# A change to a kernel

A Trainium2 kernel in raw Bass. Each change is traced through the code before it is run; then its result is given, and at the end why.

## The inputs

From the reference program:

~~~python
kernel_name = 'mk_seq_postln_d1_jaxref_r8_af33ec'
_drawn_inputs = setup_inputs
def setup_inputs(seed: int=0):
    np.random.seed(seed)
    _w = jnp.asarray
    def _L0_attn_setup():
        import jax, jax.numpy as jnp
        import numpy as np
        B, S, D = (4, 512, 128)
        key = jax.random.key(seed)
        ks = jax.random.split(key, 7)
        scale = 1.0 / np.sqrt(D)
        return {'x': jax.random.normal(ks[0], (B, S, D), dtype=jnp.float32), 'W_in': jax.random.normal(ks[1], (D, D), dtype=jnp.float32) * scale, 'W_select': jax.random.normal(ks[2], (D, D), dtype=jnp.float32) * scale, 'W_gate': jax.random.normal(ks[3], (D, D), dtype=jnp.float32) * scale, 'W_out': jax.random.normal(ks[4], (D, D), dtype=jnp.float32) * scale, 'W_delta': jax.random.normal(ks[5], (D, D), dtype=jnp.float32) * scale, 'log_a': jax.random.normal(ks[6], (D,), dtype=jnp.float32) * 0.1}
    _L0_attn_in = _L0_attn_setup()
    def _L0_ffn_setup():
        import jax, jax.numpy as jnp
        import numpy as np
        TOPK = 8
        BN_EPS = 1e-05
        key = jax.random.key(seed)
        ks = jax.random.split(key, 5)
        b, n, d = (2, 128, 128)
        h, nk, kd = (8, 32, 128)
        ne = nk * nk
        scale = 0.02
        return {'inputs': jax.random.normal(ks[0], (b, n, d), jnp.float32), 'gamma': jnp.ones((d,), jnp.float32), 'beta': jnp.zeros((d,), jnp.float32), 'w_q': jax.random.normal(ks[1], (2 * h * kd, d), jnp.float32) * scale, 'keys': jax.random.normal(ks[2], (h, nk, 2, kd), jnp.float32) * scale, 'key_in': jax.random.normal(ks[3], (ne, d), jnp.float32) * scale, 'key_out': jax.random.normal(ks[4], (ne, d), jnp.float32) * scale}
    _L0_ffn_in = _L0_ffn_setup()
    _d = {'L0_attn_x': _L0_attn_in['x'], 'L0_attn_W_in': _L0_attn_in['W_in'], 'L0_attn_W_select': _L0_attn_in['W_select'], 'L0_attn_W_gate': _L0_attn_in['W_gate'], 'L0_attn_W_out': _L0_attn_in['W_out'], 'L0_attn_W_delta': _L0_attn_in['W_delta'], 'L0_attn_log_a': _L0_attn_in['log_a'], 'L0_ffn_gamma': _L0_ffn_in['gamma'], 'L0_ffn_beta': _L0_ffn_in['beta'], 'L0_ffn_w_q': _L0_ffn_in['w_q'], 'L0_ffn_keys': _L0_ffn_in['keys'], 'L0_ffn_key_in': _L0_ffn_in['key_in'], 'L0_ffn_key_out': _L0_ffn_in['key_out']}
    _x0 = _d['L0_attn_x']
    _d['L0_attn_x'] = jax.random.normal(jax.random.fold_in(jax.random.key(seed), 1), (4, 1024, 128), dtype=_x0.dtype)
    del _x0
    return _d
def setup_inputs(seed=0):
    import zlib
    import numpy as np
    out = dict(_drawn_inputs(seed))
    spreads = {'L0_ffn_gamma': (1.0, 0.6), 'L0_ffn_beta': (0.0, 0.8)}
    factors = {'L0_attn_log_a': 7.388,
     'L0_ffn_w_q': 8.0,
     'L0_ffn_keys': 8.0,
     'L0_ffn_key_in': 8.0,
     'L0_ffn_key_out': 8.0}
    for name, (base, spread) in spreads.items():
        noise = np.random.default_rng([zlib.crc32(name.encode()), seed]).standard_normal(out[name].shape)
        drawn = base * np.exp(spread * noise) if base else spread * noise
        out[name] = jnp.asarray(drawn.astype(out[name].dtype))
    for name, factor in factors.items():
        out[name] = (out[name] * factor).astype(out[name].dtype)
    return out
~~~

## The kernel

This version passes the check below. Parts that the changes do not touch are left out, as marked.

~~~python
from contextlib import ExitStack
import concourse.bass as bass
from concourse import mybir
ALU = mybir.AluOpType
ACT = mybir.ActivationFunctionType
AX_X = mybir.AxisListType.X
F32 = mybir.dt.float32
F16 = mybir.dt.float16
U16 = mybir.dt.uint16
U32 = mybir.dt.uint32
I32 = mybir.dt.int32
P = 128
LN_EPS = 1e-5
BN_EPS = 1e-5
W_SCALE = 2.0 ** 14
REPLACED = -3.0e38
CODE_BASE = 128
def seqffn_kernel(nc, x, w_in, w_select, w_gate, w_out, w_delta, log_a, gamma, beta, w_q, keys,
                  key_in, key_out, out):
    B, S, D = x.shape
    H, NK, _, KD = keys.shape
    NE = NK * NK
    TOPK = 8
    T = B * S // P
    CH = 4
    CW = CH * P
    NCH = T // CH
    GR = 4
    NG = NCH // GR
    ROW_CH = S // CW
    ROWS = 2 * H
    NCAND = 20
    SL = H * TOPK
    JL, JH = 4, NK // 4
    assert D == P and KD == P and NK == 32 and H == 8 and NE == JH * P and GR % ROW_CH == 0
    x_v = x.rearrange("b (n p) d -> p (b n) d", p=P)
    out_v = out.rearrange("b (n p) d -> p (b n) d", p=P)
    with ExitStack() as ctx:
        def sb(name, shape, dt=F32):
            return ctx.enter_context(nc.sbuf_tensor(name, shape, dt))
# ... lines 41 to 47 left out
        iota_i = sb("iota_i", [P, 2, NK, 2], I32)
        iota = sb("iota", [P, 2, NK, 2], F16)
        eps = sb("eps", [P, 1])
# ... lines 51 to 53 left out
        nat = sb("nat", [P, 17, P])
        trn = sb("trn", [P, 17, P])
        ko = sb("ko", [P, JH, P])
        msim = sb("msim", [P, ROWS * NK])
        stage = sb("stage", [P, (GR * CH + ROWS) * P])
        xs = stage[:, 0:GR * CW].rearrange("p (k t d) -> p k t d", k=GR, t=CH)
        wq = stage[:, GR * CW:].rearrange("p (r d) -> p r d", r=ROWS)
        arena = sb("arena", [P, 27648])
        xT, absd, ex1, lnd, relu, sp, decay, tin, sel, gate, states, outg = (
            arena[:, i * GR * CW:(i + 1) * GR * CW].rearrange("p (k w) -> p k w", k=GR) for i in range(12))
        st1 = sb("st1", [P, T, 6])
# ... lines 65 to 71 stand in the diff
        bsc = sb("bsc", [P, 2])
        RH = 2 * H
        xn = sb("xn", [P, 2, P])
        sims = sb("sims", [P, 2, ROWS, NK])
        vals = sb("vals", [P, 2, RH, TOPK])
        idx = sb("idx", [P, 2, RH, TOPK], U32)
        ixf = sb("ixf", [P, RH, TOPK])
        iyf = sb("iyf", [P, RH, TOPK])
        cand = sb("cand", [P, RH, NCAND])
        code = sb("code", [P, RH, NCAND])
        top = sb("top", [P, RH, TOPK])
        dif = sb("dif", [P, RH, NCAND])
        ex = sb("ex", [P, RH * NCAND])
        marked = sb("marked", [P, RH, NCAND])
# ... lines 86 to 91 left out
        codes = sb("codes", [P, 2, 2 * SL], U16)
        lists = sb("lists", [P, 4, 2 * SL], F16)
        listsT = sb("listsT", [P, 4, P], F16)
        HW = P // 2 * NK
        assert stage.shape[1] == NK * P
        pev = tuple(x.rearrange("p (j t) -> p j t", j=NK) for x in (arena[:, 0:NK * P], stage[:, :]))
        gl = arena[:, 4096:8192].rearrange("p (j w) -> p j w", j=JH)
        pt = arena[:, 8192:12288].rearrange("p (j w) -> p j w", j=JH)
        gl_last = arena[:, 12288 + 3 * HW:12288 + 5 * HW].rearrange("p (j w) -> p j w", j=JH)
        hots = arena[:, 12288:12288 + 7 * HW].bitcast(F16)
        hoty = hots[:, 0:2 * HW].rearrange("p (t k s) -> p t k s", k=NK, s=2)
        hotx = hots[:, 2 * HW:6 * HW].rearrange("p (b t k s) -> p b t k s", b=2, k=NK, s=2)
        hotw = hots[:, 6 * HW:14 * HW].rearrange("p (b w t k s) -> p b w t k s", b=2, w=2, k=NK, s=2)
# ... lines 105 to 110 left out
        words16 = words[:, :, :, :].rearrange("p w h c -> p w (h c)").bitcast(U16).rearrange(
            "p w (c s) -> p w c s", s=2)
        picked16 = picked[:, :, :, :].rearrange("p w h k -> p w (h k)").bitcast(U16).rearrange(
# ... lines 114 to 116 left out
            "p (k s) -> p s k", s=2)
        b_xT, b_delta, b_in, b_sel, b_gate = bank(0), (bank(1), bank(2)), bank(3), bank(4), bank(5)
        b_y1 = (bank(6), bank(7))
        b_w, b_m = (bank(7), bank(6), bank(0), bank(1), bank(2)), bank(0)
        b_x1T = tuple(bank(1 + i) for i in range(GR))
        b_sim, b_y2 = (bank(4), bank(5)), bank(6)
        b_g = (bank(6), bank(7))
        b_lists = bank(7)[:, 0:256].bitcast(F16)
        names = """passed iota_done ld_w ld_wout ld_keys ld_rest ld_x ld_x0 ld_x1 ld_x2 ld_x3 c_ident c_iota c_misc
            w_trn w_evac m_mm m_evac c_cols c_nega
            xT_mm xT_evac z_delta z_in z_sel z_gate abs_done relu_done e_done ln_done sp_raw sp_done decay_done
# ... lines 128 to 134 stand in the diff
        s = {n: sem(n) for n in names}
        W_GROUPS = ((0, 4), (4, 5), (5, 9), (9, 13), (13, 17))
        block = ctx.enter_context(nc.Block())
        def wait(eng, name, value):
            if isinstance(value, int) and value <= 0:
                return
            eng.wait_ge(s[name], value)
        def hold(eng, name, value):
            wait(eng, name, value)
            if not isinstance(value, int):
                eng.sem_inc(s["passed"], 1)
        @block.sync
        def _(sp_eng):
# ... lines 148 to 156 left out
            for k in range(B):
                n = T // B
# ... lines 159 to 164 left out
            for jl in range(JL):
                for dst, src in ((nat[32 * jl:32 * jl + 32, 9:17, :], key_in), (ko[32 * jl:32 * jl + 32, :, :], key_out)):
                    sp_eng.dma_start(dst, src.rearrange("(i l h) d -> l i h d", l=JL, h=JH)[jl]).then_inc(s["ld_keys"], 16)
            sp_eng.dma_start(wq[:, :, :], w_q.rearrange("(r k) d -> k r d", k=P)).then_inc(s["ld_keys"], 16)
            last = NCH - 1
            def relayout(q):
                hold(sp_eng, "p_evac", q * 8 + 8)
                if q is last:
                    sp_eng.wait_ge(s["a_last"], JH)
                else:
                    wait(sp_eng, "a_done", q * JH)
                for b in range(2):
                    for e in range(2):
                        c, rows = 2 * b + e, slice(64 * e + 32 * b, 64 * e + 32 * b + 32)
                        for jl in range(JL):
                            sp_eng.dma_start(pt[32 * jl:32 * jl + 32, :, c * P:(c + 1) * P],
                                             pev[b][rows, jl * JH:(jl + 1) * JH, :]).then_inc(s["relaid"], 16)
            def store(q):
                wait(sp_eng, "out_done", q + 1)
                sp_eng.dma_start(out_v[:, bass.ds(q * CH, CH), :], outb[:, :, :]).then_inc(s["stored"], 16)
            relayout(0)
            with sp_eng.Fori(1, last) as q:
                relayout(q)
                store(q - 1)
            relayout(last)
            store(last - 1)
            store(last)
            sp_eng.wait_ge(s["stored"], 16 * NCH)
        @block.gpsimd
# ... lines 194 to 201 stand in the diff
                                   pattern=[[-1, P]], channel_multiplier=1).then_inc(s["c_ident"], 1)
            pool.iota(iota_i[:, 0], pattern=[[NK, NK], [0, 2]], base=0, channel_multiplier=0)
            pool.iota(iota_i[:, 1], pattern=[[1, NK], [0, 2]], base=0, channel_multiplier=0).then_inc(s["c_iota"], 1)
            def update(g, k):
                c = g * GR + k
                wait(pool, "tin_done", c + 1)
                wait(pool, "sel_done", c + 1)
                pool.tensor_tensor(tin[:, k], tin[:, k], sel[:, k], ALU.mult).then_inc(s["upd_done"], 1)
            def gate_out(g, k):
                c = g * GR + k
                wait(pool, "scan_done", c + 1)
                wait(pool, "gate_done", c + 1)
                wait(pool, "y1_mm", c + 1 - GR)
                pool.tensor_tensor(outg[:, k], states[:, k], gate[:, k], ALU.mult).then_inc(s["gated"], 1)
# ... lines 216 to 227 left out
            with pool.Fori(1, NG) as g:
                x1_back(g)
            def low_part(m, par, hf):
# ... lines 231 to 234 left out
                pool.tensor_tensor(
                    hotw[:, par, 1, g, :, :], hoty[:, g, :, :],
                    w_lo.unsqueeze(2).to_broadcast([P, 32, NK, 2]), ALU.mult).then_inc(s["hotlo_done"], 1)
            def candidate_sums(m):
                wait(pool, "vals_done", m * 2 + 2)
                wait(pool, "marked_done", m)
                vx, vy = vals[:, 0], vals[:, 1]
                pool.tensor_tensor(cand[:, :, 0:8], vx[:, :, 0:1].to_broadcast([P, RH, 8]), vy, ALU.add)
                pool.tensor_tensor(cand[:, :, 8:12], vx[:, :, 1:2].to_broadcast([P, RH, 4]), vy[:, :, 0:4], ALU.add)
                pool.tensor_tensor(cand[:, :, 12:16].rearrange("p h (a b) -> p h a b", a=2),
                                   vx[:, :, 2:4].unsqueeze(3).to_broadcast([P, RH, 2, 2]),
                                   vy[:, :, 0:2].unsqueeze(2).to_broadcast([P, RH, 2, 2]), ALU.add)
                pool.tensor_tensor(cand[:, :, 16:20], vx[:, :, 4:8], vy[:, :, 0:1].to_broadcast([P, RH, 4]),
                                   ALU.add).then_inc(s["cand_done"], 1)
                wait(pool, "cand_done", m + 1)
# ... lines 250 to 256 stand in the diff
                pool.tensor_copy(lists[:, 2, :], flat).then_inc(s["whi_done"], 1)
                wait(pool, "whi_done", m + 1)
                pool.tensor_tensor(lists[:, 3, :], flat, lists[:, 2, :], ALU.subtract).then_inc(s["wlo_done"], 1)
            def candidate_codes(m):
                hold(pool, "idx_done", m * 2 + 2)
                pool.tensor_copy(iyf[:, :, :], idx[:, 1])
                pool.tensor_scalar(ixf[:, :, :], idx[:, 0], float(CODE_BASE), float(NK), ALU.add, ALU.mult).then_inc(
                    s["ixf_done"], 1)
                wait(pool, "ixf_done", m + 1)
                wait(pool, "hi_done", m)
                iy = iyf[:, :, :]
                pool.tensor_tensor(code[:, :, 0:8], ixf[:, :, 0:1].to_broadcast([P, RH, 8]), iy, ALU.add)
                pool.tensor_tensor(code[:, :, 8:12], ixf[:, :, 1:2].to_broadcast([P, RH, 4]), iy[:, :, 0:4], ALU.add)
                pool.tensor_tensor(code[:, :, 12:16].rearrange("p h (a b) -> p h a b", a=2),
                                   ixf[:, :, 2:4].unsqueeze(3).to_broadcast([P, RH, 2, 2]),
                                   iy[:, :, 0:2].unsqueeze(2).to_broadcast([P, RH, 2, 2]), ALU.add)
                pool.tensor_tensor(code[:, :, 16:20], ixf[:, :, 4:8], iy[:, :, 0:1].to_broadcast([P, RH, 4]),
                                   ALU.add).then_inc(s["code_done"], 1)
            def weigh(q, jhs):
                wait(pool, "relaid", q * 256 + 256)
                for jh in jhs:
                    wait(pool, "gelu_done", q * JH + (jh + 1))
                    by_token = gl[:, jh].rearrange("p (n c) -> p n c", c=4)
                    pool.tensor_tensor(by_token, pt[:, jh].rearrange("p (c n) -> p n c", c=4), by_token,
                                       ALU.mult).then_inc(s["a_done"], 1)
            def quad(q, before, before2):
                candidate_sums(q * 2)
                candidate_codes(q * 2)
# ... lines 285 to 290 stand in the diff
                if before2:
                    weigh(q - 2, range(JH // 2, JH))
                candidate_sums(q * 2 + 1)
# ... lines 294 to 299 stand in the diff
            with pool.Fori(2, NCH) as q:
                quad(q, True, True)
            low_part(T // 2 - 1, 1, 0)
            low_part(T // 2 - 1, 1, 1)
        @block.scalar
        def _(act):
            act.dma_start(cols[:, 0:1], log_a.rearrange("(d o) -> d o", o=1)).then_inc(s["ld_rest"], 16)
            act.dma_start(cols[:, 1:2], gamma.rearrange("(d o) -> d o", o=1)).then_inc(s["ld_rest"], 16)
            act.dma_start(cols[:, 2:3], beta.rearrange("(d o) -> d o", o=1)).then_inc(s["ld_rest"], 16)
            act.dma_start(nat[:, 4, :], w_out).then_inc(s["ld_wout"], 16)
            def weights_out(g):
                lo, hi = W_GROUPS[g]
                act.wait_ge(s["w_trn"], g + 1)
                act.activation(trn[:, lo:hi, :], b_w[g][:, 0:(hi - lo) * P], ACT.Copy).then_inc(s["w_evac"], 1)
            weights_out(0)
# ... lines 315 to 318 left out
            def group(g):
# ... lines 320 to 322 left out
                    wait(act, "e_done", c + 1 - GR)
                    act.activation(absd[:, k], b_delta[k % 2], ACT.Abs).then_inc(s["abs_done"], 1)
                    wait(act, "z_in", c + 1)
                    wait(act, "scan_done", c + 1 - GR)
                    act.activation(tin[:, k], b_in, ACT.Tanh).then_inc(s["tin_done"], 1)
                    wait(act, "abs_done", c + 1)
                    wait(act, "ln_done", c + 1 - GR)
                    act.activation(ex1[:, k], absd[:, k], ACT.Exp, scale=-1.0).then_inc(s["e_done"], 1)
                for k in range(GR):
                    c = g * GR + k
# ... lines 333 to 338 stand in the diff
                    wait(act, "upd_done", c + 1 - GR)
                    act.activation(sel[:, k], b_sel, ACT.Sigmoid).then_inc(s["sel_done"], 1)
                    wait(act, "z_gate", c + 1)
                    wait(act, "gated", c + 1 - GR)
                    act.activation(gate[:, k], b_gate, ACT.Sigmoid).then_inc(s["gate_done"], 1)
                for k in range(GR):
                    c = g * GR + k
                    wait(act, "sp_done", c + 1)
                    wait(act, "scan_done", c + 1 - GR)
                    act.activation(decay[:, k], sp[:, k], ACT.Exp, scale=neg_a[:, 0:1]).then_inc(s["decay_done"], 1)
# ... lines 349 to 356 stand in the diff
            act.wait_ge(s["c_misc"], 1)
            act.activation(rstd1[:, :], mv1[:, :, 1], ACT.Sqrt, bias=eps[:, 0:1]).then_inc(s["sd1"], 1)
            act.wait_ge(s["m_mm"], 1)
            act.activation(msim[:, :], b_m, ACT.Copy).then_inc(s["m_evac"], 1)
            def x1T_out(g):
                for k in range(GR):
                    wait(act, "x1T_mm", g * GR + (k + 1))
                    act.activation(x1T[:, bass.ds(g * (GR * CW) + k * CW, CW)], b_x1T[k], ACT.Copy).then_inc(
                        s["x1T_evac"], 1)
            x1T_out(0)
            with act.Fori(1, NG) as g:
                x1T_out(g)
            act.wait_ge(s["bmv_done"], 1)
            act.activation(bsd[:, :], bmv[:, 1:2], ACT.Sqrt, bias=eps[:, 0:1]).then_inc(s["bsd_done"], 1)
            act.wait_ge(s["bsc_done"], 1)
            act.wait_ge(s["x1T_evac"], NCH)
            def normed(m):
                wait(act, "sim_mm", m * 2)
                for t in range(2):
                    last = act.activation(xn[:, t], x1T[:, bass.ds(m * (2 * P) + t * P, P)], ACT.Identity,
                                          bias=bsc[:, 1:2], scale=bsc[:, 0:1])
                    last.then_inc(s["xn_done"], 1)
            def sims_out(m):
                for t in range(2):
                    wait(act, "sim_mm", m * 2 + (t + 1))
                    wait(act, "idx_done", m * 2 - 1 + t)
                    act.activation(sims[:, t].rearrange("p r k -> p (r k)"), b_sim[t], ACT.Copy).then_inc(
                        s["sims_ready"], 1)
            def exps(m):
                wait(act, "dif_done", m + 1)
                wait(act, "lo_done", m)
                act.activation(ex[:, :], dif[:, :, :].rearrange("p h c -> p (h c)"), ACT.Exp).then_inc(s["ex_done"], 1)
                wait(act, "ex_done", m + 1)
                wait(act, "picked_done", m)
                act.activation(words16[:, :, :, 0], ex16, ACT.Copy).then_inc(s["lo_done"], 1)
            def convert(m):
                wait(act, "codes_done", m + 1)
                wait(act, "lists_mm", m)
                act.activation(lists[:, 0:2, :], codes[:, :, :], ACT.Copy).then_inc(s["conv_done"], 1)
            def lists_out(m):
                wait(act, "lists_mm", m + 1)
                wait(act, "hot_done", m * 2)
                wait(act, "hotlo_done", m * 2)
                act.activation(listsT[:, :, :].rearrange("p f t -> p (f t)"), b_lists, ACT.Copy).then_inc(s["lists_evac"], 1)
            def p_out(q, pair, hf):
                wait(act, "p_mm", q * 4 + (2 * pair + hf + 1))
                if pair == 0 and hf == 0:
                    wait(act, "relaid", q * 256)
                for b in range(2):
# ... lines 406 to 415 stand in the diff
                wait(act, "mv2_done", q + 1)
                wait(act, "nmr2_done", q)
                wait(act, "out_done", q)
                act.activation(rstd2[:, :], mv2[:, :, 1], ACT.Sqrt, bias=eps[:, 0:1]).then_inc(s["sd2"], 1)
            def norm_out(q):
                wait(act, "nmr2_done", q + 1)
                wait(act, "stored", q * 16)
                for t in range(CH):
# ... lines 424 to 430 stand in the diff
                if before2:
                    gelus(q - 2)
                exps(q * 2)
# ... lines 434 to 467 stand in the diff
            norm_out(NCH - 1)
        @block.vector
        def _(dve):
            dve.wait_ge(s["c_iota"], 1)
            dve.tensor_copy(iota[:, :, :, :], iota_i[:, :, :, :]).then_inc(s["iota_done"], 1)
            def evac_x(g, k):
                c = g * GR + k
                wait(dve, "xT_mm", c + 1)
                wait(dve, "z_gate", c + 1 - GR)
                dve.tensor_copy(xT[:, k], b_xT).then_inc(s["xT_evac"], 1)
# ... lines 478 to 490 left out
            def scan(g, k):
# ... lines 492 to 496 left out
                dve.tensor_tensor_scan(states[:, k], decay[:, k], tin[:, k],
                                       0.0 if k % ROW_CH == 0 else states[:, k - 1, CW - 1:CW],
                                       ALU.mult, ALU.add).then_inc(s["scan_done"], 1)
# ... lines 500 to 528 left out
            dve.wait_ge(s["st1_done"], T)
# ... lines 530 to 533 left out
            dve.tensor_scalar(mv1[:, :, 0], mv1[:, :, 0], 0.5, None, ALU.mult).then_inc(s["mv1_done"], 1)
            dve.scalar_tensor_tensor(out=mv1[:, :, 1], in0=mv1[:, :, 1], scalar=0.25, in1=mv1[:, :, 1],
                                     op0=ALU.mult, op1=ALU.mult).then_inc(s["mv1_done"], 1)
            dve.wait_ge(s["mv1_done"], 5)
            dve.scalar_tensor_tensor(out=mv1[:, :, 1], in0=rstd1[:, :], scalar=1.0 / D, in1=mv1[:, :, 1],
                                     op0=ALU.mult, op1=ALU.add).then_inc(s["mv1_done"], 1)
# ... lines 540 to 542 left out
            def norm_x1(g, k):
                wait(dve, "x1T_mm", g * GR + (k + 1 - GR))
                wait(dve, "x1_copy", g * GR + (k + 1 - GR))
                for t in range(CH):
                    n = g * (GR * CH) + (k * CH + t)
                    last = dve.tensor_scalar(xs[:, k, t:t + 1, :], x1[:, bass.ds(n, 1), :], mv1[:, bass.ds(n, 1), 0],
                                             rstd1[:, bass.ds(n, 1)], ALU.subtract, ALU.mult)
# ... lines 550 to 561 left out
            with dve.Fori(1, NG) as g:
                norm_group(g)
            dve.wait_ge(s["bst_done"], NCH)
# ... lines 565 to 568 left out
            dve.tensor_tensor(bsc[:, 0:1], bsd[:, :], cols[:, 1:2], ALU.mult).then_inc(s["bsc_half"], 1)
            dve.wait_ge(s["bsc_half"], 1)
            dve.tensor_tensor(bsd[:, :], bsc[:, 0:1], bmv[:, 0:1], ALU.mult).then_inc(s["bsc_mu"], 1)
# ... lines 572 to 575 left out
            def spread(f, hf):
                v = listsT[:, f, 64 * hf:64 * hf + 64].rearrange("p (g s) -> p g s", s=2)
                return v.unsqueeze(2).to_broadcast([P, 32, NK, 2])
            def hot_y(m, hf):
                wait(dve, "lists_evac", m + 1)
                wait(dve, "hotlo_done", m * 2 - 1 + hf)
                dve.tensor_tensor(hoty[:, hot_slice(hf)], iota[:, 1].unsqueeze(1).to_broadcast([P, 32, NK, 2]),
                                  spread(1, hf), ALU.is_equal).then_inc(s["hoty_done"], 1)
            def hot_x(m, par, hf):
                wait(dve, "p_mm", m * 2 - 3 + hf)
                dve.tensor_tensor(hotx[:, par, hot_slice(hf)], iota[:, 0].unsqueeze(1).to_broadcast([P, 32, NK, 2]),
                                  spread(0, hf), ALU.is_equal)
            def hot_w(m, par, hf):
# ... lines 589 to 595 stand in the diff
                        p, h = r // H, r % H
                        last = dve.max(vals[:, p, t * H + h, :], sims[:, t, r, :])
                    last.then_inc(s["vals_done"], 1)
                wait(dve, "code_done", m)
                for t in range(2):
                    hold(dve, "vals_done", m * 2 + (t + 1))
                    for r in range(ROWS):
                        p, h = r // H, r % H
                        last = dve.max_index(idx[:, p, t * H + h, :], vals[:, p, t * H + h, :], sims[:, t, r, :])
                    last.then_inc(s["idx_done"], 1)
                if hot_before:
                    hot_y(m - 1, 0)
                    hot_x(m - 1, hot_par, 0)
                hold(dve, "cand_done", m + 1)
                for r in range(RH):
                    last = dve.max(top[:, r, :], cand[:, r, :])
                last.then_inc(s["top_done"], 1)
                if hot_before:
                    hot_w(m - 1, hot_par, 0)
                    hot_y(m - 1, 1)
                hold(dve, "top_done", m + 1)
                for r in range(RH):
                    last = dve.match_replace(marked[:, r, :], top[:, r, :], cand[:, r, :], REPLACED)
                last.then_inc(s["marked_done"], 1)
                if hot_before:
# ... lines 621 to 653 stand in the diff
                wait(dve, "wlo_done", m)
                dve.scalar_tensor_tensor(out=wk[:, :, :], in0=exk[:, :, :], scalar=W_SCALE,
                                         in1=zinv[:, :].unsqueeze(2).to_broadcast([P, RH, TOPK]), op0=ALU.mult,
                                         op1=ALU.mult).then_inc(s["wk_done"], 1)
            def residual(q, y2=b_y2):
                wait(dve, "out_done", q)
                wait(dve, "y2_mm", q + 1)
                dve.tensor_tensor(zf[:, :, :], y2.rearrange("p (t d) -> p t d", t=CH), x1[:, bass.ds(q * CH, CH), :],
                                  ALU.add).then_inc(s["zf_done"], 1)
                wait(dve, "zf_done", q + 1)
                for t in range(CH):
                    last = dve.bn_stats(st2[:, t, :], zf[:, t, :])
                last.then_inc(s["st2_done"], 1)
                hold(dve, "st2_done", q + 1)
                for t in range(CH):
                    last = dve.bn_aggr(mv2[:, t, :], st2[:, t, :])
                last.then_inc(s["mv2_done"], 1)
            def scales(q):
                wait(dve, "sd2", q + 1)
                dve.reciprocal(rstd2[:, :], rstd2[:, :]).then_inc(s["rstd2_done"], 1)
# ... lines 674 to 691 stand in the diff
                by_token = gl[:, jh].rearrange("p (n c) -> p n c", c=4)
                dve.tensor_tensor(by_token, pt[:, jh].rearrange("p (c n) -> p n c", c=4), by_token,
                                  ALU.mult).then_inc(s["a_last"], 1)
            dve.wait_ge(s["relaid"], 256 * NCH)
            dve.wait_ge(s["gelu_done"], JH * NCH)
            for t in range(CH):
                at = slice(t * P, (t + 1) * P)
                by_token = gl_last[:, :, at].rearrange("p j (n c) -> p j n c", c=4)
                dve.tensor_tensor(by_token, pt.rearrange("p j (c t n) -> p j t n c", c=4, t=CH)[:, :, t], by_token,
                                  ALU.mult).then_inc(s["tile_done"], 1)
            residual(NCH - 2)
            scales(NCH - 2)
            residual(NCH - 1, psum[:, 0:512])
            scales(NCH - 1)
        @block.tensor
        def _(pe):
# ... lines 708 to 718 left out
            def project(g, k, which):
                c = g * GR + k
                wait(pe, "xT_evac", c + 1)
                for n in which:
                    to, done, used, uses = (
                        (b_delta[k % 2], "z_delta", "relu_done", c - 1), (b_in, "z_in", "tin_done", c),
                        (b_sel, "z_sel", "sel_done", c), (b_gate, "z_gate", "gate_done", c))[n]
                    wait(pe, used, uses)
                    pe.matmul(to, trn[:, n, :], xT[:, k], start=True, stop=True).then_inc(s[done], 1)
            def project_out(g, k):
                c = g * GR + k
                wait(pe, "gated", c + 1)
                wait(pe, "x1_sum", c - 1)
                for t in range(CH):
                    last = pe.matmul(b_y1[k % 2][:, t * P:(t + 1) * P], outg[:, k, t * P:(t + 1) * P], trn[:, 4, :],
                                     start=True, stop=True)
                last.then_inc(s["y1_mm"], 1)
            pe.wait_ge(s["c_ident"], 2)
            turn_x(0, 0)
            pe.wait_ge(s["ld_w"], 64)
            weights(0)
            pe.wait_ge(s["w_evac"], 1)
            for g in range(NG):
                for k in range(GR):
# ... lines 743 to 758 stand in the diff
                weights(g)
            for k in range(GR):
                project_out(NG - 1, k)
            pe.wait_ge(s["w_evac"], 5)
            for r in range(ROWS):
                p, h = r // H, r % H
                last = pe.matmul(b_m[:, r * NK:(r + 1) * NK], wq[:, r, :],
                                 trn[:, 5 + 2 * (h // 4) + p, (h % 4) * NK:(h % 4 + 1) * NK], start=True, stop=True)
            last.then_inc(s["m_mm"], 1)
            def turn_x1(g):
# ... lines 769 to 775 left out
            with pe.Fori(1, NG) as g:
                turn_x1(g)
            pe.wait_ge(s["m_evac"], 1)
            pe.wait_ge(s["x1T_evac"], NCH)
            def scores(m):
                for t in range(2):
                    wait(pe, "xn_done", m * 2 + (t + 1))
                    wait(pe, "sims_ready", m * 2 - 1 + t)
                    pe.matmul(b_sim[t], xn[:, t], msim[:, :], start=True, stop=True).then_inc(s["sim_mm"], 1)
            def lists_turned(m):
                wait(pe, "conv_done", m + 1)
                wait(pe, "wlo_done", m + 1)
                wait(pe, "lists_evac", m)
# ... lines 789 to 791 left out
            def scatter(m, par, hf):
                wait(pe, "p_evac", m * 4 + 2 * hf)
                wait(pe, "hot_done", m * 2 + (hf + 1))
                hold(pe, "hotlo_done", m * 2 + (hf + 1))
                for k in range(16):
                    for e in range(2):
                        two = slice(32 * hf + 2 * k, 32 * hf + 2 * k + 2)
                        for tile in range(2):
                            rows = slice(64 * tile, 64 * tile + 64)
                            at = 1024 * tile + 2 * NK * k
                            for part in range(2):
                                last = pe.matmul(psum[64 * e:64 * e + 64, at:at + 2 * NK],
                                                 hotx[rows, par, two, :, e].rearrange("p b i -> p (b i)"),
# ... lines 805 to 816 stand in the diff
                              x1T[:, bass.ds(q * CW, CW)], start=True, stop=True).then_inc(s["g_mm"], 1)
            def experts_out(q, to=b_y2, a=gl, weighed="a_done", jhs_weighed=None):
                if jhs_weighed is not None:
                    wait(pe, weighed, jhs_weighed)
                for t in range(CH):
                    if jhs_weighed is None:
                        wait(pe, weighed, t + 1)
                    for jh in range(JH):
# ... lines 825 to 860 stand in the diff
_INS = ['L0_attn_x', 'L0_attn_W_in', 'L0_attn_W_select', 'L0_attn_W_gate', 'L0_attn_W_out', 'L0_attn_W_delta',
        'L0_attn_log_a', 'L0_ffn_gamma', 'L0_ffn_beta', 'L0_ffn_w_q', 'L0_ffn_keys', 'L0_ffn_key_in',
        'L0_ffn_key_out']
def kernel(**inputs):
    import numpy as _np
    import concourse.bacc as _bacc
    from concourse import mybir as _mybir
    from concourse.bass_utils import run_bass_kernel_spmd as _run
    nc = _bacc.Bacc("TRN2", target_bir_lowering=False, num_devices=1)
    arrays, args = {}, []
# ... lines 871 to 879 left out
~~~

## The check

Each version is built for the chip and then run in the instruction-level simulator with its race detector on. The run must end, and the outputs must be finite and agree with the reference within bounds. A version can fail by a data race, a semaphore race, a deadlock, NaN or inf, wrong values, a read of memory that it has not written, or a refusal by the build. The simulator fills memory that was never written with NaN and refuses most reads of bytes that still belong to an earlier tile. The race detector takes semaphore waits and drains, with what follows from them, as order. Queue order serves between TensorE's matmuls and transposes, except in the row-tile case below; on another engine it does not order a compute instruction's write after an earlier compute instruction's read, whatever the distance. It also counts as data races, when nothing orders them, two engines on one PSUM bank and 32-partition quadrant, reads included; two matmuls from different row tiles of one tiling mode into one bank and quadrant; and two Pool instructions in which different Q7 cores both read or both write the same 16 partitions, the cores being counted from each operand's start partition. A wait on an engine's compute instruction covers its earlier compute instructions. Most reads of SBUF or PSUM bytes last written under another tensor's name are refused, padding included.

## Change 1, to the kernel above

~~~diff
--- before.py
+++ after.py
@@ -65,7 +65,7 @@
         mv1 = sb("mv1", [P, T, 2])
         rstd1 = sb("rstd1", [P, T])
         x1 = sb("x1", [P, T, P])
-        x1T = sb("x1T", [P, (T + 4) * P])
+        x1T = sb("x1T", [P, T * P])
         bst = sb("bst", [P, NCH, 6])
         bmv = sb("bmv", [P, 2])
         bsd = sb("bsd", [P, 1])
@@ -128,7 +128,7 @@
             tin_done sel_done gate_done upd_done scan_done gated y1_mm x1_sum st1_done mv1_done sd1 rstd1_done
             nrm x1T_mm x1T_evac bst_done x1_copy bmv_done bsd_done bsd_inv bsc_half bsc_mu bsc_done
             xn_done sim_mm sims_ready vals_done idx_done ixf_done cand_done top_done dif_done ex_done
-            lo_done code_done marked_done hi_done picked_done exk_done codes_done z_done zinv_done
+            lo_done code_done marked_done hi_done hi2_done picked_done exk_done codes_done z_done zinv_done
             wk_done whi_done wlo_done conv_done lists_mm lists_evac hoty_done hot_done hotlo_done
             p_mm p_evac relaid g_mm gelu_done a_done a_last tile_done y2_mm zf_done st2_done mv2_done sd2 rstd2_done nmr2_done
             out_done stored""".split()
@@ -194,8 +194,7 @@
         def _(pool):
             pool.memset(ident[:, :], 0.0)
             pool.memset(ident16[:, :], 0.0)
-            pool.memset(eps[:, :], LN_EPS)
-            pool.memset(x1T[:, T * P:(T + 4) * P], 0.0).then_inc(s["c_misc"], 1)
+            pool.memset(eps[:, :], LN_EPS).then_inc(s["c_misc"], 1)
             pool.wait_ge(s["c_misc"], 1)
             for m in (ident, ident16):
                 pool.affine_select(out=m[:, :], in_=m[:, :], compare_op=ALU.not_equal, fill=1.0, base=0,
@@ -250,7 +249,15 @@
                 wait(pool, "ex_done", m)
                 pool.tensor_tensor(dif[:, :, :], cand[:, :, :], cand[:, :, 0:1].to_broadcast([P, RH, NCAND]),
                                    ALU.subtract).then_inc(s["dif_done"], 1)
+            def high_halves(m):
+                hold(pool, "hi_done", m + 1)
+                pool.tensor_copy(words16[:, 1, :, 1], words16[:, 0, :, 1]).then_inc(s["hi2_done"], 1)
             def halves(m):
+                wait(pool, "conv_done", m)
+                hold(pool, "picked_done", m + 1)
+                pool.tensor_scalar(codes[:, 0, :], picked16[:, 0, :, 1], NK * (NK - 1), None, ALU.bitwise_and)
+                pool.tensor_scalar(codes[:, 1, :], picked16[:, 0, :, 1], NK - 1, None,
+                                   ALU.bitwise_and).then_inc(s["codes_done"], 1)
                 wait(pool, "lists_mm", m)
                 hold(pool, "wk_done", m + 1)
                 flat = wk[:, :, :].rearrange("p h k -> p (h k)")
@@ -285,6 +292,7 @@
                 if before:
                     low_part(q * 2 - 1, 1, 0)
                     low_part(q * 2 - 1, 1, 1)
+                high_halves(q * 2)
                 if before2:
                     weigh(q - 2, range(JH // 2))
                 halves(q * 2)
@@ -294,6 +302,7 @@
                 candidate_codes(q * 2 + 1)
                 low_part(q * 2, 0, 0)
                 low_part(q * 2, 0, 1)
+                high_halves(q * 2 + 1)
                 halves(q * 2 + 1)
             quad(0, False, False)
             quad(1, True, False)
@@ -333,6 +342,8 @@
                     wait(act, "e_done", c + 1)
                     wait(act, "sp_raw", c + 1 - GR)
                     act.activation(lnd[:, k], ex1[:, k], ACT.Ln, bias=1.0).then_inc(s["ln_done"], 1)
+                if g == 0:
+                    weights_out(1)
                 for k in range(GR):
                     c = g * GR + k
                     wait(act, "z_sel", c + 1)
@@ -349,8 +360,6 @@
             act.wait_ge(s["c_nega"], 1)
             for g in range(NG):
                 group(g)
-                if g == 0:
-                    weights_out(1)
             for g in range(2, 5):
                 weights_out(g)
             act.wait_ge(s["mv1_done"], 6)
@@ -406,10 +415,10 @@
                     src = psum[:, 0:2048].rearrange("p (t k b j) -> p b j t k", t=2, b=2, j=NK)[:, b]
                     dst = pev[b].rearrange("p j (t h k) -> p j t h k", t=CH, h=2)[:, :, 2 * pair:2 * pair + 2, hf]
                     act.activation(dst, src, ACT.Copy, scale=1.0 / W_SCALE).then_inc(s["p_evac"], 1)
-            def gelus(q, banks=b_g, to=gl, jhs=range(JH)):
+            def gelus(q, banks=b_g, to=gl):
                 if to is gl:
                     wait(act, "y2_mm", q)
-                for jh in jhs:
+                for jh in range(JH):
                     wait(act, "g_mm", q * JH + (jh + 1))
                     act.activation(to[:, jh], banks[jh % len(banks)], ACT.Gelu).then_inc(s["gelu_done"], 1)
             def spread2(q):
@@ -424,7 +433,7 @@
                     last = act.activation(outb[:, t, :], zf[:, t, :], ACT.Identity, bias=nmr2[:, t:t + 1],
                                           scale=rstd2[:, t:t + 1])
                 last.then_inc(s["out_done"], 1)
-            def quad(q, before, before2):
+            def quad(q, before, before2, last=False):
                 if before:
                     lists_out(q * 2 - 1)
                     p_out(q - 1, 0, 1)
@@ -434,34 +443,39 @@
                 if before:
                     p_out(q - 1, 1, 0)
                 sims_out(q * 2 + 1)
-                normed(q * 2 + 2)
+                if not last:
+                    normed(q * 2 + 2)
                 convert(q * 2)
                 lists_out(q * 2)
                 if before:
                     p_out(q - 1, 1, 1)
                 exps(q * 2 + 1)
-                sims_out(q * 2 + 2)
-                normed(q * 2 + 3)
+                if not last:
+                    sims_out(q * 2 + 2)
+                    normed(q * 2 + 3)
                 p_out(q, 0, 0)
+                if last:
+                    gelus(q - 1)
+                    convert(q * 2 + 1)
                 if before2:
                     spread2(q - 2)
                     norm_out(q - 2)
-                convert(q * 2 + 1)
+                if not last:
+                    convert(q * 2 + 1)
             normed(0)
             sims_out(0)
             normed(1)
             quad(0, False, False)
             quad(1, True, False)
             quad(2, True, True)
-            with act.Fori(3, NCH) as q:
+            with act.Fori(3, NCH - 1) as q:
                 quad(q, True, True)
+            quad(NCH - 1, True, True, last=True)
             lists_out(T // 2 - 1)
             p_out(NCH - 1, 0, 1)
-            gelus(NCH - 2, jhs=range(JH // 2))
+            gelus(NCH - 1, b_sim, gl_last)
             p_out(NCH - 1, 1, 0)
-            gelus(NCH - 2, jhs=range(JH // 2, JH))
             p_out(NCH - 1, 1, 1)
-            gelus(NCH - 1, b_sim, gl_last)
             spread2(NCH - 2)
             norm_out(NCH - 2)
             spread2(NCH - 1)
@@ -589,7 +603,7 @@
                 wait(dve, "hoty_done", m * 2 + (hf + 1))
                 dve.tensor_tensor(hotw[:, par, 0, hot_slice(hf)], hoty[:, hot_slice(hf)], spread(2, hf),
                                   ALU.mult).then_inc(s["hot_done"], 1)
-            def step(m, hot_par, hot_before, norm_quad=None):
+            def step(m, hot_par, hot_before, norm_quad=None, scaled=True):
                 for t in range(2):
                     hold(dve, "sims_ready", m * 2 + (t + 1))
                     for r in range(ROWS):
@@ -621,33 +635,30 @@
                     hot_x(m - 1, hot_par, 1)
                 wait(dve, "code_done", m + 1)
                 wait(dve, "marked_done", m + 1)
-                for w in range(2):
-                    last = dve.scalar_tensor_tensor(
-                        out=words16[:, w, :, 1],
-                        in0=marked[:, :, :].rearrange("p h c -> p (h c)"), scalar=REPLACED / 2,
-                        in1=code[:, :, :].rearrange("p h c -> p (h c)"),
-                        op0=ALU.is_lt, op1=ALU.mult)
-                last.then_inc(s["hi_done"], 1)
+                dve.scalar_tensor_tensor(
+                    out=words16[:, 0, :, 1],
+                    in0=marked[:, :, :].rearrange("p h c -> p (h c)"), scalar=REPLACED / 2,
+                    in1=code[:, :, :].rearrange("p h c -> p (h c)"),
+                    op0=ALU.is_lt, op1=ALU.mult).then_inc(s["hi_done"], 1)
                 if hot_before:
                     hot_w(m - 1, hot_par, 1)
                 if norm_quad is not None:
                     residual(norm_quad)
+                wait(dve, "codes_done", m)
                 wait(dve, "lo_done", m + 1)
                 hold(dve, "hi_done", m + 1)
                 for w in range(2):
+                    if w == 1:
+                        hold(dve, "hi2_done", m + 1)
                     for r in range(RH):
                         last = dve.max(picked[:, w, r, :], words[:, w, r, :])
                 last.then_inc(s["picked_done"], 1)
-                wait(dve, "conv_done", m)
                 wait(dve, "picked_done", m + 1)
                 dve.tensor_copy(exk16, picked16[:, :, :, 0]).then_inc(s["exk_done"], 1)
-                dve.tensor_scalar(codes[:, 0, :], picked16[:, 0, :, 1], NK * (NK - 1), None, ALU.bitwise_and)
-                if norm_quad is not None:
+                if norm_quad is not None and scaled:
                     scales(norm_quad)
                 wait(dve, "exk_done", m + 1)
                 dve.reduce_sum(zsum[:, :], exk[:, :, :], AX_X).then_inc(s["z_done"], 1)
-                dve.tensor_scalar(codes[:, 1, :], picked16[:, 0, :, 1], NK - 1, None,
-                                  ALU.bitwise_and).then_inc(s["codes_done"], 1)
                 wait(dve, "z_done", m + 1)
                 dve.reciprocal(zinv[:, :], zsum[:, :]).then_inc(s["zinv_done"], 1)
                 wait(dve, "zinv_done", m + 1)
@@ -674,18 +685,20 @@
                 wait(dve, "rstd2_done", q + 1)
                 dve.scalar_tensor_tensor(out=nmr2[:, :], in0=mv2[:, :, 0], scalar=-1.0, in1=rstd2[:, :],
                                          op0=ALU.mult, op1=ALU.mult).then_inc(s["nmr2_done"], 1)
-            def quad(q, before, before2):
+            def quad(q, before, before2, scaled=True):
                 step(q * 2, 1, before)
-                step(q * 2 + 1, 0, True, q - 2 if before2 else None)
+                step(q * 2 + 1, 0, True, q - 2 if before2 else None, scaled)
             quad(0, False, False)
             quad(1, True, False)
             quad(2, True, True)
-            with dve.Fori(3, NCH) as q:
+            with dve.Fori(3, NCH - 1) as q:
                 quad(q, True, True)
+            quad(NCH - 1, True, True, scaled=False)
             for hf in range(2):
                 hot_y(T // 2 - 1, hf)
                 hot_x(T // 2 - 1, 1, hf)
                 hot_w(T // 2 - 1, 1, hf)
+            scales(NCH - 3)
             dve.wait_ge(s["relaid"], 256 * (NCH - 1))
             for jh in range(JH):
                 dve.wait_ge(s["gelu_done"], (NCH - 2) * JH + (jh + 1))
@@ -743,16 +756,19 @@
                     if k + 1 < GR:
                         turn_x(g, k + 1)
                     project(g, k, (0, 1))
-                for k in range(GR if g else 0):
-                    project_out(g - 1, k)
-                for k in range(GR):
-                    project(g, k, (2, 3))
                 if g == 0:
                     pe.wait_ge(s["ld_wout"], 16)
                     weights(1)
+                else:
                     pe.wait_ge(s["w_evac"], 2)
+                    for k in range(2):
+                        project_out(g - 1, k)
+                for k in range(GR):
+                    project(g, k, (2, 3))
                 if g + 1 < NG:
                     turn_x(g + 1, 0)
+                for k in range(2, GR if g else 0):
+                    project_out(g - 1, k)
             pe.wait_ge(s["ld_keys"], 16 * 11)
             pe.wait_ge(s["relu_done"], NCH)
             for g in range(2, 5):
@@ -805,12 +821,12 @@
                                                  hotw[rows, par, part, two, :, e].rearrange("p b j -> p (b j)"),
                                                  start=(part == 0), stop=(part == 1))
                 last.then_inc(s["p_mm"], 1)
-            def experts_in(q, banks=b_g, jhs=range(JH)):
+            def experts_in(q, banks=b_g, lists_before=None):
                 n = len(banks)
-                if banks is b_g and jhs[0] == 0:
+                if banks is b_g:
                     wait(pe, "zf_done", q)
-                    wait(pe, "lists_evac", q * 2 + 4)
-                for jh in jhs:
+                    wait(pe, "lists_evac", lists_before)
+                for jh in range(JH):
                     if jh >= n:
                         wait(pe, "gelu_done", q * JH + (jh + 1 - n))
                     pe.matmul(banks[jh % n], trn[:, 9 + jh, :],
@@ -825,36 +841,38 @@
                         last = pe.matmul(to[:, t * P:(t + 1) * P],
                                          a[:, jh, t * P:(t + 1) * P], ko[:, jh, :], start=(jh == 0), stop=(jh == JH - 1))
                 last.then_inc(s["y2_mm"], 1)
-            def quad(q, before, before2):
+            def quad(q, before, before2, last=False):
                 if before:
                     lists_turned(q * 2 - 1)
                 scores(q * 2 + 1)
                 if before2:
-                    experts_in(q - 2)
+                    experts_in(q - 2, lists_before=q * 2)
                 if before:
                     scatter(q * 2 - 1, 1, 0)
                     scatter(q * 2 - 1, 1, 1)
                 if before2:
                     wait(pe, "gelu_done", (q - 1) * JH)
                 lists_turned(q * 2)
-                scores(q * 2 + 2)
+                if not last:
+                    scores(q * 2 + 2)
                 if before2:
                     experts_out(q - 2, jhs_weighed=(q - 1) * JH)
                 scatter(q * 2, 0, 0)
+                if last:
+                    experts_in(q - 1, lists_before=q * 2 + 1)
                 scatter(q * 2, 0, 1)
             scores(0)
             quad(0, False, False)
             quad(1, True, False)
             quad(2, True, True)
-            with pe.Fori(3, NCH) as q:
+            with pe.Fori(3, NCH - 1) as q:
                 quad(q, True, True)
+            quad(NCH - 1, True, True, last=True)
+            pe.wait_ge(s["gelu_done"], (NCH - 1) * JH)
             lists_turned(T // 2 - 1)
-            experts_in(NCH - 2, jhs=range(JH // 2))
+            experts_in(NCH - 1, b_sim)
             scatter(T // 2 - 1, 1, 0)
-            experts_in(NCH - 2, jhs=range(JH // 2, JH))
             scatter(T // 2 - 1, 1, 1)
-            pe.wait_ge(s["sims_ready"], T + 2)
-            experts_in(NCH - 1, b_sim)
             experts_out(NCH - 2, weighed="a_last", jhs_weighed=JH)
             pe.wait_ge(s["p_evac"], NCH * 8)
             experts_out(NCH - 1, psum[:, 0:512], gl_last, "tile_done")
~~~

### Trace

1. The hunks in order.
- `x1T` shrinks from (T+4)·P to T·P columns.
- Semaphore `hi2_done` is new.
- The Pool memset of the x1T pad goes; `c_misc` moves to the `eps` memset.
- Pool gains `high_halves` (words16) and the two `codes` masks, in `halves`.
- Pool `quad` calls `high_halves` for both steps.
- ACT `weights_out(1)` moves into group 0, after the Ln loop.
- `gelus` loses `jhs`.
- ACT `quad` gets `last`: it skips normed and sims_out past the end, and adds `gelus(q - 1)` and an early `convert`. The tail is reordered.
- DVE `step` writes one high half, waits `codes_done` and `hi2_done`, and may skip `scales`; `scales(NCH - 3)` moves after the final hot loops.
- PE: w_out weights and `project_out` are reordered, `experts_in` takes `lists_before`, and the last quad and tail change.

2. Constants: B·S = 4096, so T = 32, NCH = 8, NG = 2, ROW_CH = 2, and steps m run 0 to 15.

3. Does anything still read x1T past column 4096? ACT calls normed(0), normed(1), then normed(2q+2) and normed(2q+3) for q = 0..6. The last is normed(15), reading columns 3840..4095. Quad 7 skips both under `if not last`. PE scores are 0, then 2q+1 and 2q+2 up to 14, then 15 in quad 7. sims_out matches, ending with sims_out(15). The pad has no reader left.

4. Does `c_misc` still cover the ident memsets? The increment sits on the third memset, and a wait on an instruction covers its earlier ones. ACT's wait for eps also holds.

5. weights_out(1): ACT waits `w_trn` 2 after its group 0 Ln loop. PE issues weights(1) after the group 0 projections (0, 1), and these need tin_done and relu_done, not sel. No cycle appears there. Bank 6 is next written by project_out(0, 0), behind `pe.wait_ge(s["w_evac"], 2)`, which orders both the bank reuse and the read of `trn[:, 4, :]`.

6. project_out(0, 2) and (0, 3) now follow project(1, k, (2, 3)). Those projections need sel_done and gate_done up to 7, for which ACT needs upd_done and gated counts of group 0. The old order needed gated 4 before any z_sel of group 1, so group 0 gating does not hang on group 1 selection. The Pool and DVE group orders are partly left out, and no conflict is visible in the printed lines.

7. words16: DVE writes `words16[:, 0, :, 1]` and increments hi_done. Pool waits hi_done m+1 and copies to `words16[:, 1, :, 1]`. Could Pool overwrite word 1 while step m-1 still reads it? That step's max instructions precede the step m write, so hi_done m+1 covers them. Could DVE rewrite word 0 under the Pool read? Step m-1 held hi2_done m before its second max loop, which closes it. ACT writes the other halfwords, after `picked_done` m.

8. codes: Pool waits conv_done m and picked_done m+1, then masks. DVE rewrites picked only after `wait(dve, "codes_done", m)`. convert(m) waits codes_done m+1. Bytes and order hold. Whether Pool may run `bitwise_and` on U16, the Trainium skill does not say; a doubt of legality stays.

9. Loop order of Pool against DVE for m = 1: DVE waits codes_done 1, from halves(0). Pool's halves(0) masks before it waits wk_done 1, and DVE issues wk in step 0. candidate_sums(1) follows halves(0), with no cycle. A middle trip, m = 8, has the same pattern with counts 8 and 9.

10. Middle quad q = 5 on ACT: spread2(3) waits mv2_done 4, and norm_out(3) waits nmr2_done 4. DVE quad 5 runs step(11, …, norm_quad=3) with scaled True, so residual(3) gives mv2_done 4 and scales(3) gives nmr2_done 4 inside the same step. ACT then reaches convert(11). This is sound.

11. Last quad, q = 7, on ACT: p_out(7, 0, 0); gelus(6); convert(15); spread2(5); norm_out(5). Only after the quad comes `lists_out(T // 2 - 1)`, which is lists_out(15). norm_out(5) begins with `wait(act, "nmr2_done", q + 1)`, so it needs 6.

12. Who raises nmr2_done to 6? `scales` is its only printed incrementer. Quads 2..6 on DVE call scales(0)..scales(4), so the count is 5. Quad 7 is called with `scaled=False`, and `if norm_quad is not None and scaled:` skips scales(5). It comes later as `scales(NCH - 3)`, scales(5), behind the loop over hf that calls hot_y(15, hf), hot_x and hot_w.

13. What does hot_y(15, 0) wait for? `wait(dve, "lists_evac", m + 1)` gives 16. lists_evac is raised only by lists_out. ACT has issued lists_out(0) to lists_out(14): quad 0 gives lists 0, and quads 1..7 give 2q-1 and 2q, ending at 13 and 14. The count is 15. The sixteenth is lists_out(15), behind norm_out(5) in ACT program order.

14. The cycle: ACT stands in norm_out(5) on nmr2_done 6; DVE stands in hot_y(15, 0) on lists_evac 16; each supplier lies behind the other's wait on its own queue. Could another call of either break it? The tail scales(6) and scales(7) are later still on DVE, and no other engine touches these counts in the printed lines. Could the other lines of norm_out matter? Its two waits are printed, the first of them being the blocking one.

15. Is the block reached? gelus(6) in quad 7 needs g_mm 49..56. PE experts_in(6) needs zf_done 6, from residual(5) in step 15, and lists_evac 15, which lists_out(14) gives. residual(5) needs y2_mm 6, from experts_out(5) earlier in PE's quad 7. `wait(act, "y2_mm", 6)` in gelus holds too. If one of these failed, the run would stall anyway. spread2(5) needs mv2_done 6 and nmr2_done 5, both present. So ACT arrives at norm_out(5).

16. Remaining tail: PE waits gelu_done 56, then lists_turned(15), whose conv_done 16 and wlo_done 16 do arrive. experts_in(7, b_sim) writes banks 4 and 5 after sims reads long past. PE scatter(15) then waits hot_done 31, which never comes, so PE and SP stall as well.

17. Weighing: the ACT–DVE cycle at the last quad is present on every schedule, with fixed counts 5 of 6 and 15 of 16. The open question on Pool's bitwise operand comes earlier, at the build, but is only possible. The memory reuses traced are ordered. The forecast is a deadlock in which `norm_out(5)` and `hot_y(15, 0)` wait on each other.

Verdict before the run: it deadlocks (chance of passing: 3 in 100).

### Result

The version was refused by the build.

~~~text
AssertionError: tensor_scalar on nc.gpsimd: op0=bitwise_and and op1=bypass must each be one of bypass, add, subtract, mult, max, min, is_equal, is_gt, is_ge, is_le, is_lt, the Pool engine's TENSOR_SCALAR op set (neuron-cc: NCC_IXCG966 "Instruction engine check failed (Pool)"; a bit-vector op pair is a Vector-engine-only form there, NCC_IBIR766). not_equal and the bit-vector ops run on nc.vector.tensor_scalar; divide, pow, mod and abs_max on neither engine's tensor_scalar
  line 193, in seqffn_kernel: @block.gpsimd
  line 307, in _: quad(0, False, False)
  line 298, in quad: halves(q * 2)
  line 258, in halves: pool.tensor_scalar(codes[:, 0, :], picked16[:, 0, :, 1], NK * (NK - 1), None, ALU.bitwise_and)
~~~

## Trying a fix

The build refuses `pool.tensor_scalar(codes[:, 0, :], ...)` in `halves`, first reached from `quad(0, False, False)`: Pool's op set lacks `bitwise_and`. The change moved both masks from the Vector queue to Pool; the second mask has the same fault. The repair has to return both to Vector, behind `picked_done` m + 1 and `conv_done` m, and keep `codes_done` on the second. Placing them before `scales` keeps `codes_done` independent of `sd2`. Pool's copy in `high_halves` can stay.

Steps 11 to 14 also found a cycle that this refusal hides: `norm_out(5)` needs `nmr2_done` 6 from `scales(NCH - 3)`, behind `hot_y(15, 0)`, which needs `lists_evac` 16. That call has to precede the hot loop; it stays outside `step`.

~~~diff
--- before.py
+++ after.py
@@ -254,9 +254,4 @@
                 pool.tensor_copy(words16[:, 1, :, 1], words16[:, 0, :, 1]).then_inc(s["hi2_done"], 1)
             def halves(m):
-                wait(pool, "conv_done", m)
-                hold(pool, "picked_done", m + 1)
-                pool.tensor_scalar(codes[:, 0, :], picked16[:, 0, :, 1], NK * (NK - 1), None, ALU.bitwise_and)
-                pool.tensor_scalar(codes[:, 1, :], picked16[:, 0, :, 1], NK - 1, None,
-                                   ALU.bitwise_and).then_inc(s["codes_done"], 1)
                 wait(pool, "lists_mm", m)
                 hold(pool, "wk_done", m + 1)
@@ -656,4 +651,8 @@
                 wait(dve, "picked_done", m + 1)
                 dve.tensor_copy(exk16, picked16[:, :, :, 0]).then_inc(s["exk_done"], 1)
+                wait(dve, "conv_done", m)
+                dve.tensor_scalar(codes[:, 0, :], picked16[:, 0, :, 1], NK * (NK - 1), None, ALU.bitwise_and)
+                dve.tensor_scalar(codes[:, 1, :], picked16[:, 0, :, 1], NK - 1, None,
+                                  ALU.bitwise_and).then_inc(s["codes_done"], 1)
                 if norm_quad is not None and scaled:
                     scales(norm_quad)
@@ -695,9 +694,9 @@
                 quad(q, True, True)
             quad(NCH - 1, True, True, scaled=False)
+            scales(NCH - 3)
             for hf in range(2):
                 hot_y(T // 2 - 1, hf)
                 hot_x(T // 2 - 1, 1, hf)
                 hot_w(T // 2 - 1, 1, hf)
-            scales(NCH - 3)
             dve.wait_ge(s["relaid"], 256 * (NCH - 1))
             for jh in range(JH):
~~~

Both masks run on the engine that ran them before, and `codes_done` 16 comes before the last `scales` wait, so `convert(15)` and `spread2(5)` can supply `sd2` 6. `scales(5)` then raises `nmr2_done` to 6 before `hot_y(15, 0)` waits, and `lists_out(15)` follows. The counts close through the tail. Risks are the left-out lines of the reordered first phase, and the unproven `high_halves` and bank reuse; a pass is more likely than not. Chance of passing: 77 in 100.

The patched version passed the check.

The run confirms that the version with both masks on DVE and `scales(NCH - 3)` before the hot loop passes; it was not run on a chip. It cures the refusal. The cycle was never run, so no run tests the move of `scales` alone. The patch gives up the masks on Pool and the place of `scales(NCH - 3)` behind the hot loop. The kept `wait(dve, "codes_done", m)` is now spare, since `lo_done` m + 1 follows `convert(m - 1)`. Delaying `norm_out(5)` past `lists_out(15)` would also break the cycle, so "has to precede the hot loop" was too strict. The wait called the last `scales` wait is that of `scales(5)`; `scales(6)` and `scales(7)` come later.

## Why change 1 failed

The deciding rule comes from the build's own message: Pool's `tensor_scalar` accepts a fixed set of arithmetic and compare ops, and bit-vector ops belong to the Vector engine. Before the change the same masks stood on `dve`, where these ops are accepted. The wait cycle is a separate fault that the refusal kept from being run: no queue may wait for a count whose only supplier stands behind that wait's own result.

On a chip. The build refuses this version, so no program exists and nothing reaches a chip.

The trace in hindsight. Step 8 went wrong: it met the deciding question, the legality of `bitwise_and` on Pool, and left it as a doubt. Step 17 then ranked that doubt below the cycle as "only possible". The printed code gave a warning: the diff takes two bit-vector masks off `dve`, and every other printed Pool `tensor_scalar` or `tensor_tensor` uses only add, subtract or mult. That is a hint, not proof. A build refusal also precedes any hang.

Steps 11 to 14 hold on a recount: five calls of `scales` before the final hot loop against a need for `nmr2_done` 6, and `lists_evac` 15 against 16.

Step 16 misplaces PE's stall in that cycle: `experts_in(NCH - 1, b_sim)` has two banks, so from jh = 2 it waits for `gelu_done` 57, which `gelus(NCH - 1, b_sim, gl_last)` supplies only behind `norm_out(5)` on ACT. PE would stop there and not reach scatter(15).

Step 9 traced the waits of the moved masks, which is beside the point, as no such program can be built.

To carry over. When a change moves an instruction from the Vector engine to Pool, check its ALU op against Pool's set for that instruction before tracing any waits: a `tensor_scalar` with `bitwise_and` is refused there.
